# A change to a kernel

A Trainium2 kernel in raw Bass. Each change is traced through the code before it is run; then its result is given, and at the end why.

## The kernel

This version passes the check below. Parts that the changes do not touch are left out, as marked.

~~~python
from contextlib import ExitStack
import concourse.bass as bass
from concourse import mybir
ALU = mybir.AluOpType
ACT = mybir.ActivationFunctionType
F32 = mybir.dt.float32
F32R = mybir.dt.float32r
I32 = mybir.dt.int32
U32 = mybir.dt.uint32
U8 = mybir.dt.uint8
AX = mybir.AxisListType
P = 128
MASK_TERM = -1e-32
SIGMA_EPS = 1e-8
LN_EPS = 1e-5
TOPK_EPS = 1e-6
def gated_block(nc, x, xT, ctx_in, mask, smalls, Wout, bout, w13, w2, out):
    NB, SQ, H = x.shape
    SK = ctx_in.shape[3]
    D = 32
    E, NQ, _, UW = w13.shape
    HC = H // P
    QW = UW // HC // 2
    I = NQ * QW
    IC = I // P
    T = NB * SQ
    KT = -(-SK // P)
    KP = KT * P
    VW = 2 * D
    CAP = -(-T // P) * P
    ROWS = E * CAP + P
    TILES = 2 * T // P + E + 1
    QC = QW // P
    W_UNITS = 2 * NQ + 2
    NO_TOKEN = 1 << 12
    QR = D + E
    O_K, O_V, O_BQ, O_KVB, O_G = HC * QR, HC * QR + HC * D, HC * QR + 2 * HC * D, HC * QR + 2 * HC * D + D, HC * QR + 2 * HC * D + D + 1
    NSM = smalls.shape[1]
    assert NQ * 2 * QW * 4 <= 8192 and 4 * D == P and NSM == O_G + 2
    mask = mask.bitcast(U8).rearrange("(p n) -> p n", p=P)
    es = ExitStack()
    with es:
        def sem(name):
            return es.enter_context(nc.semaphore(name))
        def sb(stack, name, shape, dt=F32):
            return stack.enter_context(nc.sbuf_tensor(name, shape, dt))
        xn2_d = nc.dram_tensor("xn2_d", [T, H], F32).ap()
        lists_d = nc.dram_tensor("lists_d", [ROWS, 2], I32).ap()
        out_rows = out.rearrange("b s d -> (b s) d")
        turnA = es.enter_context(nc.psum_tensor("turnA", [P, 1024], F32))
        turnB = es.enter_context(nc.psum_tensor("turnB", [P, 1024], F32))
        kvp = es.enter_context(nc.psum_tensor("kvp", [P, 1024], F32))
        scp = es.enter_context(nc.psum_tensor("scp", [P, 1024], F32))
        outp = turnA[:, 0:512]
# ... lines 55 to 61 left out
        ident = sb(es, "ident", [P, P])
        ones = sb(es, "ones", [P, P])
        stage13 = sb(es, "stage13", [P, NQ, HC, 2 * QW])
        stage2 = sb(es, "stage2", [P, IC, H])
        w13h = sb(es, "w13h", [P, NQ, HC, 2 * QW], F32R)
        w13l = sb(es, "w13l", [P, NQ, HC, 2 * QW], F32R)
        first_tile = sb(es, "first_tile", [1, E + 1], I32)
        last_tile = sb(es, "last_tile", [1, E + 1], I32)
        tile_row = sb(es, "tile_row", [1, TILES], I32)
        a = ExitStack()
        NC, NX, NT = 3, 6, 3
        ctx_t = [sb(a, f"ctx_t{i}", [P, HC, SK]) for i in range(NC)]
        x_t = [sb(a, f"x_t{i}", [SQ, H]) for i in range(NX)]
# ... lines 75 to 86 left out
        headT = sb(a, "headT", [P, SQ])
        x2 = [sb(a, f"x2{i}", [SQ, H]) for i in range(2)]
        xn2 = [sb(a, f"xn2{i}", [SQ, H]) for i in range(2)]
        sm = sb(a, "sm", [P, NSM])
        wqr = sb(a, "wqr", [P, HC, VW + E])
        wraw = sb(a, "wraw", [P, H])
        wsum = sb(a, "wsum", [P, H])
        wsumT = sb(a, "wsumT", [P, HC, P])
        wx9 = sb(a, "wx9", [P, E + 1])
        inv_h = sb(a, "inv_h", [P, P])
        sel = sb(a, "sel", [P, D])
        g_t = sb(a, "g_t", [P, 2])
# ... lines 99 to 138 left out
        a.close()
        w2h = sb(es, "w2h", [P, IC, H], F32R)
        w2l = sb(es, "w2l", [P, IC, H], F32R)
        xg = sb(es, "xg", [P, H])
        xTh = sb(es, "xTh", [P, HC, P], F32R)
        xTl = sb(es, "xTl", [P, HC, P], F32R)
        sg = [sb(es, f"sg{i}", [P, QW]) for i in range(2)]
        h_t = sb(es, "h_t", [P, NQ, QW])
        hTh = sb(es, "hTh", [P, NQ, QC * P], F32R)
        hTl = sb(es, "hTl", [P, NQ, QC * P], F32R)
        yw = sb(es, "yw", [P, H])
        ent_next = sb(es, "ent_next", [P, 2], I32)
        ent_now = sb(es, "ent_now", [P, 2], I32)
        ent = sb(es, "ent", [P, 2], I32)
        gidx = sb(es, "gidx", [P, 1], I32)
        names = """x_in0 x_in1 x_in2 x_in3 x_in4 x_in5 xT_in0 xT_in1 xT_in2 ctx_in0 ctx_in1 ctx_in2 small_in wout_in bout_in mask_in
        lists_set lists_put0 lists_put1 out_put0 out_put1 xn2_put0 xn2_put1
        ident_made ones_made inv_made sel_made zero_made iotas_made empty_made mask_made emask_made tanh_done tokens_set
        wmean_done wqr_made wraw_zero wsum_done wraw_set wsum_made wsum_turned wsumT_copied wrw_done pick_made wx9_made
        ln1_stat ln1_aggr rstd1 q_done q_scaled q_fixed q_turned qT_copied
        proj_done kv_copied v_turned v_made vsum_set scores_done sstat s_aggr sig_root sig_sum sig_rec sig_ready exp_done
        prob_turned probT_copied head_done head_copied low_done gs_made lg_made out_done x2_ready
# ... lines 161 to 166 left out
        S = {n: sem(n) for n in names}
# ... lines 168 to 172 left out
        ROUNDS = range(-1, NB + 3)
        def live(b):
            return 0 <= b < NB
        def ring(name, n, b):
            return S[f"{name}{b % n}"], 16 * (b // n + 1)
        def unit_of(weights, unit):
            gate_up, down = weights
            if unit < 2 * NQ:
                q, r = unit // 2, unit % 2
                rows = slice(r * HC // 2, (r + 1) * HC // 2)
                return gate_up[:, q, rows, :]
            u = unit - 2 * NQ
            return down[:, u * IC // 2:(u + 1) * IC // 2, :]
# ... lines 186 to 194 left out
        def _(sp):
            def load_x(b):
                sp.dma_start(x_t[b % NX][:], x[b]).then_inc(S[f"x_in{b % NX}"], 16)
            def load_xT(b):
                sp.dma_start(xT_t[b % NT][:], xT[b]).then_inc(S[f"xT_in{b % NT}"], 16)
            def load_ctx(b):
                sp.dma_start(ctx_t[b % NC][:], ctx_in[b]).then_inc(S[f"ctx_in{b % NC}"], 16)
            sp.dma_start(sm[:], smalls).then_inc(S["small_in"], 16)
            load_x(0)
            load_xT(0)
            load_ctx(0)
            sp.dma_start(mask_u[:], mask).then_inc(S["mask_in"], 16)
            load_x(1)
            load_xT(1)
            sp.dma_start(stage2[:, 0:HC, :], Wout.rearrange("(c p) n -> p c n", p=P)).then_inc(S["wout_in"], 16)
            sp.wait_ge(S["wraw_zero"], 1)
            for r in range(2):
                sp.dma_start(wraw[VW * r + D:VW * r + D + 1, :], bout.rearrange("(o d) -> o d", o=1)).then_inc(S["bout_in"], 16)
            load_ctx(1)
            load_x(2)
            load_xT(2)
            load_ctx(2)
            sp.wait_ge(S["empty_made"], 1)
            sp.dma_start(lists_d.rearrange("(p r) t -> p r t", p=P), empty[:]).then_inc(S["lists_set"], 16)
            for b in range(3, NB):
                if b >= NX:
                    sp.wait_ge(S["x2_ready"], b - NX + 1)
                load_x(b)
                sp.wait_ge(S["q_done"], b - NT + 1)
                load_xT(b)
                sp.wait_ge(S["proj_done"], b - NC + 1)
                load_ctx(b)
            sp.wait_ge(S["wsum_done"], 1)
            for q in range(NQ):
                sp.dma_start(stage13[:, q, :, :], w13[0, q].rearrange("p (c n) -> p c n", c=HC)).then_inc(S[f"st13_{q}"], 16)
            for u in range(2):
                sp.dma_start(stage2[:, u * IC // 2:(u + 1) * IC // 2, :], w2[0, u].rearrange("p (c n) -> p c n", n=H)
                             ).then_inc(S[f"st2_{u}"], 16)
            sp.wait_ge(S["attn_done"], 4)
            sp.wait_ge(S["gathered"], 16)
            with sp.Fori(1, E) as e:
                for q in range(NQ):
                    sp.wait_ge(S["w_lo"], e * W_UNITS - W_UNITS + 2 * q + 2)
                    sp.dma_start(stage13[:, q, :, :], w13[bass.ds(e, 1), q].rearrange("o p (c n) -> p (o c) n", c=HC)
                                 ).then_inc(S[f"st13_{q}"], 16)
                for u in range(2):
                    sp.wait_ge(S["w_lo"], e * W_UNITS - 1 + u)
                    sp.dma_start(stage2[:, u * IC // 2:(u + 1) * IC // 2, :],
                                 w2[bass.ds(e, 1), u].rearrange("o p (c n) -> p (o c) n", n=H)
                                 ).then_inc(S[f"st2_{u}"], 16)
        @block.tensor
        def _(pe):
# ... lines 247 to 253 left out
            def turn_query(b):
                pe.wait_ge(S["q_fixed"], 2 * (b + 1))
                pe.transpose(qTp, qn[:], ident[0:SQ, 0:SQ]).then_inc(S["q_turned"], 1)
            def project(b):
                pe.wait_ge(*ring("ctx_in", NC, b))
                pe.wait_ge(S["qT_copied"], b + 1)
                for step in range(HC // 2):
                    for k0, k1 in ((0, 512), (512, SK)):
                        for strip in range(4):
                            c = step + HC // 2 * (strip % 2)
                            o = (O_K if strip < 2 else O_V) + c * D
                            mm = pe.matmul(kvp[strip * D:(strip + 1) * D, k0:k1], sm[:, o:o + D],
                                           ctx_t[b % NC][:, c, k0:k1], start=(step == 0), stop=(step == HC // 2 - 1))
                mm.then_inc(S["proj_done"], 1)
            def turn_prob(b):
                pe.wait_ge(S["exp_done"], b + 1)
                if b >= 2:
                    pe.wait_ge(S["hr_done"], 2 * (b - 1))
                for k in range(KT):
                    o = k // 3 * 512 + k % 3 * SQ
                    mm = pe.transpose(turnB[:, o:o + SQ], prob[b % 2][:, k * P:(k + 1) * P], ident[0:SQ, 0:SQ])
                mm.then_inc(S["prob_turned"], 1)
            def turn_values(b):
                pe.wait_ge(S["kv_copied"], b + 1)
                if b >= 2:
                    pe.wait_ge(S["x2_ready"], b - 1)
                for k in range(KT):
                    mm = pe.matmul(vP[:, k * D:(k + 1) * D], kv[b % 2][VW:2 * VW, k * P:(k + 1) * P], sel[VW:2 * VW, :],
                                   start=True, stop=True)
                mm.then_inc(S["v_turned"], 1)
            def scores(b):
                for k0, k1 in ((0, 512), (512, SK)):
                    mm = pe.matmul(scp[0:SQ, k0:k1], qT[b % 2][:], kv[b % 2][0:VW, k0:k1], start=True, stop=True)
                mm.then_inc(S["scores_done"], 1)
            def heads(b):
                pe.wait_ge(S["probT_copied"], b + 1)
                pe.wait_ge(S["v_made"], b + 1)
                pe.wait_ge(S["vsum_set"], b + 1)
                pe.wait_ge(S["q_fixed"], 2 * min(b + 3, NB))
                for step in range(KT // 2):
                    for strip in range(2):
                        k = strip * KT // 2 + step
                        mm = pe.matmul(hd[strip * VW:(strip + 1) * VW, :], vn[b % 2][:, k, :], probT[:, k, :],
                                       start=(step == 0), stop=(step == KT // 2 - 1))
                mm.then_inc(S["head_done"], 1)
            def ranks(b):
                pe.wait_ge(S["both_made"], b + 1)
                pe.wait_ge(S["taken_made"], b + 1)
                pe.matmul(rank, tri[:], both[:], start=True, stop=False)
                pe.matmul(rank, ones[0:SQ, 0:SQ], taken[:, b, :], start=False, stop=True).then_inc(S["rank_done"], 1)
            def outputs(b):
                pe.wait_ge(S["head_copied"], b + 1)
                pe.matmul(l9, headT[:], wx9[:], start=True, stop=True).then_inc(S["low_done"], 1)
                pe.wait_ge(S["v_made"], min(b + 2, NB))
                pe.matmul(outp[0:SQ, :], headT[:], wsum[:], start=True, stop=True).then_inc(S["out_done"], 1)
            def sum_weights():
                pe.wait_ge(S["wout_in"], 16)
                pe.wait_ge(S["v_made"], 1)
                for c in range(HC):
                    for r in range(2):
                        mm = pe.matmul(outp[r * VW:r * VW + D, :], sel[:], stage2[:, c, :], start=(c == 0), stop=(c == HC - 1))
                mm.then_inc(S["wsum_done"], 1)
                pe.wait_ge(S["wsum_made"], 1)
                for c in range(HC):
                    mm = pe.transpose(turnB[:, c * P:(c + 1) * P], wsum[:, c * P:(c + 1) * P], ident[:])
                mm.then_inc(S["wsum_turned"], 1)
                pe.wait_ge(S["wsumT_copied"], 1)
                pe.wait_ge(S["q_fixed"], 4)
                for c in range(HC):
                    mm = pe.matmul(small8[:, 0:E], wsumT[:, c, :], wqr[:, c, VW:VW + E], start=(c == 0), stop=(c == HC - 1))
                mm.then_inc(S["wrw_done"], 1)
                pe.wait_ge(S["wx9_made"], 1)
            pe.wait_ge(S["inv_made"], 1)
            pe.wait_ge(S["small_in"], 16)
            for c in range(HC):
                mm = pe.matmul(small8, inv_h[:], sm[:, c * QR:(c + 1) * QR], start=(c == 0), stop=(c == HC - 1))
            mm.then_inc(S["wmean_done"], 1)
            pe.wait_ge(S["ident_made"], 1)
            pe.wait_ge(S["ones_made"], 1)
            pe.wait_ge(S["sel_made"], 1)
            pe.wait_ge(S["zero_made"], 1)
            pe.wait_ge(S["wqr_made"], 3)
            for i in ROUNDS:
                if live(i):
                    project(i)
                if live(i - 1):
                    turn_prob(i - 1)
                if live(i + 1):
                    query(i + 1)
                if live(i):
                    turn_values(i)
                    scores(i)
                if live(i - 1):
                    heads(i - 1)
                if live(i + 1):
                    turn_query(i + 1)
                if i == 0:
                    sum_weights()
                if live(i - 2):
                    ranks(i - 2)
                if live(i - 1):
                    outputs(i - 1)
            pe.wait_ge(S["taken_made"], NB + 1)
            pe.wait_ge(S["kv_copied"], NB)
            pe.matmul(kvp[0:E, 800:801], taken[:, NB, :], ones[0:SQ, 0:1], start=True, stop=True).then_inc(S["cnt_done"], 1)
# ... lines 359 to 425 left out
        def _(act):
# ... lines 427 to 430 left out
            def softmax_exp(b):
                act.wait_ge(S["sig_ready"], b + 1)
                act.wait_ge(S["scores_done"], b + 1)
                if b >= 2:
                    act.wait_ge(S["prob_turned"], b - 1)
                act.activation(prob[b % 2][:, 0:SK], scp[0:SQ, 0:SK], ACT.Exp, bias=sig[:, 2:3], scale=sig[:, 1:2]
                               ).then_inc(S["exp_done"], 1)
            def copy_kv(b):
                act.wait_ge(S["proj_done"], b + 1)
                if b >= 2:
                    act.wait_ge(S["scores_done"], b - 1)
                act.activation(kv[b % 2][:, 0:SK], kvp[:, 0:SK], ACT.Identity, bias=sm[:, O_KVB:O_KVB + 1]
                               ).then_inc(S["kv_copied"], 1)
            def copy_probT(b):
                act.wait_ge(S["prob_turned"], b + 1)
                if b >= 1:
                    act.wait_ge(S["head_done"], b)
                act.activation(probT[:].rearrange("p (a k) s -> p a (k s)", a=2),
                               turnB[:].rearrange("p (a n) -> p a n", a=2)[:, :, 0:KT // 2 * SQ], ACT.Copy
                               ).then_inc(S["probT_copied"], 1)
            def normalise2(b):
                act.wait_ge(S["nmean2"], b + 1)
                if b >= 2:
                    act.wait_ge(S[f"xn2_put{b % 2}"], 16 * (b // 2))
                act.activation(xn2[b % 2][:], x2[b % 2][:], ACT.Identity, bias=rs2[:, 1:2], scale=rs2[:, 0:1]
                               ).then_inc(S["xn2_ready"], 1)
                act.wait_ge(S["xn2_ready"], b + 1)
                act.dma_start(xn2_d[b * SQ:(b + 1) * SQ, :], xn2[b % 2][:]).then_inc(S[f"xn2_put{b % 2}"], 16)
            def logit_exp(b):
                act.wait_ge(S["nlmax_done"], b + 1)
                if b >= 1:
                    act.wait_ge(S["weight_made"], b)
                act.activation(e8[:], ltop[:], ACT.Exp, bias=rs2[:, 2:3], scale=rs2[:, 0:1], accum_out=e8s[:]
                               ).then_inc(S["lexp_done"], 1)
            def copy_head(b):
                act.wait_ge(S["head_done"], b + 1)
                if b >= 1:
                    act.wait_ge(S["out_done"], b)
                act.activation(headT[:], hd, ACT.Copy).then_inc(S["head_copied"], 1)
            def copy_qT(b):
                act.wait_ge(S["q_turned"], b + 1)
                act.activation(qT[b % 2][:], qTp, ACT.Copy, scale=float(H) ** -0.5).then_inc(S["qT_copied"], 1)
            def wsum_steps():
                act.wait_ge(S["wsum_done"], 1)
                act.wait_ge(S["wraw_zero"], 1)
                for r in range(2):
                    act.activation(wraw[r * VW:r * VW + D, :], outp[r * VW:r * VW + D, :], ACT.Copy).then_inc(S["wraw_set"], 1)
                act.wait_ge(S["wsum_turned"], 1)
                act.activation(wsumT[:].rearrange("p c s -> p (c s)"), turnB[:, 0:HC * P], ACT.Copy).then_inc(S["wsumT_copied"], 1)
            def split_hi(e, unit, last):
                if unit < 2 * NQ and unit % 2 == 0:
                    act.wait_ge(S[f"st13_{unit // 2}"], e * 16 + 16)
                if unit >= 2 * NQ:
                    act.wait_ge(S[f"st2_{unit - 2 * NQ}"], e * 16 + 16)
                if last is not None:
                    if unit < 2 * NQ:
                        act.wait_ge(S["gu_done"], NQ * last + NQ + unit // 2 + 1)
                    else:
                        act.wait_ge(S["y_done"], last + 2)
                dst, src = unit_of((w13h, w2h), unit), unit_of((stage13, stage2), unit)
                act.activation(dst, src, ACT.Copy).then_inc(S["w_hi"], 1)
            for i in ROUNDS:
                if live(i - 1):
                    softmax_exp(i - 1)
                if live(i - 2):
                    act.wait_ge(S["x2_ready"], i - 1)
                    act.dma_start(out[i - 2], x2[i % 2][:]).then_inc(S[f"out_put{i % 2}"], 16)
                if live(i):
                    copy_kv(i)
                if live(i - 1):
                    copy_probT(i - 1)
                if live(i - 2):
                    normalise2(i - 2)
                    logit_exp(i - 2)
                if live(i - 1):
                    copy_head(i - 1)
                if live(i + 1):
                    copy_qT(i + 1)
                if i == 0:
                    wsum_steps()
                if i == NB + 1:
                    for unit in range(0, 2 * NQ):
                        split_hi(0, unit, None)
            act.drain().then_inc(S["attn_done"], 1)
            def x_hi(t):
                act.wait_ge(S["xg_turned"], t + 1)
                act.activation(xTh[:], scp[:, 0:H].rearrange("p (c s) -> p c s", c=HC), ACT.Copy).then_inc(S["xh_done"], 1)
            def silu(t, q):
                act.wait_ge(S["gu_done"], NQ * t + NQ + q + 1)
# ... lines 520 to 568 left out
        def _(dve):
            dve.memset(inv_h[:], 1.0 / H).then_inc(S["inv_made"], 1)
            dve.memset(ones[:], 1.0).then_inc(S["ones_made"], 1)
            dve.memset(wraw[:], 0.0).then_inc(S["wraw_zero"], 1)
            dve.memset(wx9[:], 0.0).then_inc(S["pick_made"], 1)
            dve.wait_ge(S["pick_made"], 1)
            for r in range(2):
                dve.memset(wx9[VW * r + D:VW * r + D + 1, E:E + 1], 1.0).then_inc(S["pick_made"], 1)
            dve.wait_ge(S["ident_made"], 1)
            dve.tensor_reduce(sel[:], ident[:].rearrange("p (j m) -> p m j", m=D), AX.X, ALU.add).then_inc(S["sel_made"], 1)
            def ln1_stats(b):
                dve.wait_ge(*ring("x_in", NX, b))
                dve.bn_stats(bn1[:], x_t[b % NX][:]).then_inc(S["ln1_stat"], 1)
                dve.wait_ge(S["ln1_stat"], b + 1)
                if b >= 2:
                    dve.wait_ge(S["rstd1"], b - 1)
                dve.bn_aggr(ln1[b % 2][:], bn1[:]).then_inc(S["ln1_aggr"], 1)
            def fix_query(b):
                dve.wait_ge(S["q_done"], b + 1)
                dve.wait_ge(S["rstd1"], b + 1)
                if b >= 1:
                    dve.wait_ge(S["q_turned"], b)
                dve.scalar_tensor_tensor(out=qn[:].rearrange("p (r d) -> p r d", r=2), in0=qr[:, 0:VW].rearrange("p (r d) -> p r d", r=2),
                                         scalar=rs1[b % 2][:, 0:1],
                                         in1=sm[0:SQ, O_BQ:O_BQ + D].unsqueeze(1).to_broadcast([SQ, 2, D]),
                                         op0=ALU.mult, op1=ALU.add).then_inc(S["q_fixed"], 1)
                dve.tensor_copy(la[b % 3][:], qr[:, VW:VW + E]).then_inc(S["q_fixed"], 1)
            def make_values(b):
                dve.wait_ge(S["v_turned"], b + 1)
                if b == 0:
                    dve.wait_ge(S["emask_made"], 1)
                    dve.wait_ge(S["zero_made"], 1)
                if b >= 2:
                    dve.wait_ge(S["head_done"], b - 1)
                dve.tensor_tensor(vn[b % 2][:, :, 0:D], vP.rearrange("p (k d) -> p k d", d=D),
                                  emask[:, b, :].unsqueeze(2).to_broadcast([P, KT, D]), ALU.mult).then_inc(S["v_made"], 1)
            def score_stats(b):
                dve.wait_ge(S["scores_done"], b + 1)
                if b >= 1:
                    dve.wait_ge(S["sig_ready"], b)
                half_k = SK // 2
                for j in range(2):
                    dve.bn_stats(bns[:, j, :], scp[0:SQ, j * half_k:(j + 1) * half_k]).then_inc(S["sstat"], 1)
                dve.wait_ge(S["sstat"], 2 * (b + 1))
                dve.bn_aggr(lns[:], bns[:].rearrange("p a b -> p (a b)")).then_inc(S["s_aggr"], 1)
            def finish_sigma(b):
                dve.wait_ge(S["sig_root"], b + 1)
                if b >= 1:
                    dve.wait_ge(S["exp_done"], b)
                dve.tensor_scalar(sig[:, 3:4], sig[:, 0:1], (SK / (SK - 1)) ** 0.5, SIGMA_EPS, ALU.mult, ALU.add).then_inc(S["sig_sum"], 1)
                dve.wait_ge(S["sig_sum"], b + 1)
                dve.reciprocal(sig[:, 1:2], sig[:, 3:4]).then_inc(S["sig_rec"], 1)
                dve.wait_ge(S["sig_rec"], b + 1)
                dve.tensor_scalar(sig[:, 2:3], lns[:, 0:1], sig[:, 1:2], -1.0, ALU.mult, ALU.mult).then_inc(S["sig_ready"], 1)
            def raw_logits(b):
                dve.wait_ge(S["low_done"], b + 1)
                if b >= 1:
                    dve.wait_ge(S["x2_ready"], b)
                dve.reciprocal(gs[:], l9[:, E:E + 1]).then_inc(S["gs_made"], 1)
                dve.wait_ge(S["gs_made"], b + 1)
                dve.scalar_tensor_tensor(out=lg[b % 2][:], in0=l9[:, 0:E], scalar=gs[:, 0:1], in1=la[b % 3][:],
                                         op0=ALU.mult, op1=ALU.add).then_inc(S["lg_made"], 1)
            def choose(b):
                dve.wait_ge(S["lg_made"], b + 1)
                if b >= 1:
                    dve.wait_ge(S["lexp_done"], b)
                    dve.wait_ge(S["nlmax_done"], b)
                dve.max(ltop[:], lg[b % 2][:]).then_inc(S["lmax_done"], 1)
                dve.wait_ge(S["lmax_done"], b + 1)
                dve.max_index(pidx[:], ltop[:], lg[b % 2][:]).then_inc(S["pidx_done"], 1)
                dve.wait_ge(S["pidx_done"], b + 1)
                dve.tensor_copy(idxf[:], pidx[:, 0:2]).then_inc(S["idx_cast"], 1)
                dve.wait_ge(S["idx_cast"], b + 1)
                if b == 0:
                    dve.wait_ge(S["iotas_made"], 1)
                for k in range(2):
                    dve.tensor_scalar(hot[:, k, :], e_num[:], idxf[:, k:k + 1], None, ALU.is_equal).then_inc(S["hot_made"], 1)
                dve.wait_ge(S["hot_made"], 2 * (b + 1))
                if b >= 1:
                    dve.wait_ge(S["rank_done"], b)
                dve.tensor_tensor(both[:], hot[:, 0, :], hot[:, 1, :], ALU.add).then_inc(S["both_made"], 1)
                dve.wait_ge(S["both_made"], b + 1)
                dve.wait_ge(S["taken_made"], b + 1)
                dve.tensor_tensor(taken[:, b + 1, :], taken[:, b, :], both[:], ALU.add).then_inc(S["taken_made"], 1)
            def add_attention(b):
                dve.wait_ge(S["out_done"], b + 1)
                if b >= 2:
                    dve.wait_ge(S[f"out_put{b % 2}"], 16 * (b // 2))
                    dve.wait_ge(S["xn2_ready"], b - 1)
                dve.scalar_tensor_tensor(out=x2[b % 2][:], in0=outp[0:SQ, :], scalar=gs[:, 0:1], in1=x_t[b % NX][:],
                                         op0=ALU.mult, op1=ALU.add).then_inc(S["x2_ready"], 1)
                dve.wait_ge(S["x2_ready"], b + 1)
                dve.bn_stats(bn2[:], x2[b % 2][:]).then_inc(S["ln2_stat"], 1)
                dve.wait_ge(S["ln2_stat"], b + 1)
                if b >= 1:
                    dve.wait_ge(S["nmean2"], b)
                dve.bn_aggr(ln2[:], bn2[:]).then_inc(S["ln2_aggr"], 1)
            def make_places(b):
                dve.wait_ge(S["rank_done"], b + 1)
                for k in range(2):
                    dve.tensor_tensor_reduce(out=hr[:, k, :], in0=rank, in1=hot[:, k, :], scale=1.0,
                                             scalar=0.0, op0=ALU.mult, op1=ALU.add, accum_out=place_f[:, k:k + 1]
                                             ).then_inc(S["hr_done"], 1)
                dve.wait_ge(S["hr_done"], 2 * (b + 1))
                dve.tensor_copy(place[:, b, :], place_f[:]).then_inc(S["place_made"], 1)
            def make_weights(b):
                dve.wait_ge(S["lexp_done"], b + 1)
                dve.tensor_tensor(wgt[:, 0:1], e8[:, 0:1], e8[:, 1:2], ALU.add).then_inc(S["wgt_sum"], 1)
                dve.wait_ge(S["wgt_sum"], b + 1)
                dve.scalar_tensor_tensor(out=wgt[:, 1:2], in0=e8s[:], scalar=TOPK_EPS, in1=wgt[:, 0:1],
                                         op0=ALU.mult, op1=ALU.add).then_inc(S["wgt_eps"], 1)
                dve.wait_ge(S["wgt_eps"], b + 1)
                dve.reciprocal(wgt[:, 2:3], wgt[:, 1:2]).then_inc(S["wgt_rec"], 1)
                dve.wait_ge(S["wgt_rec"], b + 1)
                if b == 0:
                    dve.wait_ge(S["tokens_set"], 1)
                dve.tensor_scalar(entry[:, b, :, 1].bitcast(F32), e8[:, 0:2], wgt[:, 2:3], g_t[0:SQ, 1:2], ALU.mult, ALU.mult
                                  ).then_inc(S["weight_made"], 1)
            def split_lo(e, unit):
                dve.wait_ge(S["w_hi"], e * W_UNITS + unit + 1)
                lo, raw, hi = (unit_of(w, unit) for w in ((w13l, w2l), (stage13, stage2), (w13h, w2h)))
                dve.tensor_tensor(lo, raw, hi.bitcast(F32), ALU.subtract).then_inc(S["w_lo"], 1)
            def wsum_steps():
                dve.wait_ge(S["wraw_set"], 2)
                dve.wait_ge(S["bout_in"], 32)
                dve.wait_ge(S["tanh_done"], 1)
                dve.tensor_scalar(wsum[:], wraw[:], g_t[:, 0:1], None, ALU.mult).then_inc(S["wsum_made"], 1)
                dve.wait_ge(S["wrw_done"], 1)
                dve.wait_ge(S["pick_made"], 3)
                dve.tensor_copy(wx9[:, 0:E], small8[:, 0:E]).then_inc(S["wx9_made"], 1)
            dve.wait_ge(S["wmean_done"], 1)
            dve.wait_ge(S["small_in"], 16)
            raw = sm[:, 0:HC * QR].rearrange("p (c n) -> p c n", c=HC)
# ... lines 702 to 704 left out
            dve.tensor_tensor(wqr[:, :, VW:VW + E], raw[:, :, D:QR], small8[:, D:QR].unsqueeze(1).to_broadcast([P, HC, E]),
                              ALU.subtract).then_inc(S["wqr_made"], 1)
            ln1_stats(0)
            for i in ROUNDS:
                if live(i - 2):
                    choose(i - 2)
                    add_attention(i - 2)
                if live(i + 1):
                    fix_query(i + 1)
                if live(i):
                    make_values(i)
                if live(i + 2):
                    ln1_stats(i + 2)
                if live(i):
                    score_stats(i)
                if i == 0:
                    wsum_steps()
                if live(i - 2):
                    make_places(i - 2)
                    make_weights(i - 2)
                if live(i - 1):
                    raw_logits(i - 1)
                if live(i):
                    finish_sigma(i)
                if i == NB + 1:
                    for unit in range(0, 2):
                        split_lo(0, unit)
            dve.wait_ge(S["cnt_done"], 1)
            dve.wait_ge(S["iotas_made"], 1)
            dve.tensor_tensor(nt[:, 0:1], kvp[0:E, 800:801], e_offf[:], ALU.add).then_inc(S["nt_f"], 1)
            dve.wait_ge(S["nt_f"], 1)
            dve.tensor_copy(cnt_i[:, 0:1], nt[:, 0:1]).then_inc(S["cnt_int"], 1)
# ... lines 737 to 747 left out
            dve.wait_ge(S["nt_f"], 2)
            dve.tensor_scalar(past[:], t_num[:], ncum[:, 0:1], nt[:, 2:3], ALU.is_ge, ALU.mult).then_inc(S["past_made"], 1)
            dve.wait_ge(S["tilerow_done"], 1)
            dve.scalar_tensor_tensor(out=tile_row[:], in0=t_num[0:1, :], scalar=float(P), in1=scp[0:1, 0:TILES],
                                     op0=ALU.mult, op1=ALU.add).then_inc(S["tiles_ready"], 1)
            for unit in range(2, 2 * NQ):
                split_lo(0, unit)
            dve.drain().then_inc(S["attn_done"], 1)
            dve.sem_inc(S["gu_done"], NQ)
            dve.sem_inc(S["h_done"], NQ)
            dve.sem_inc(S["ht_done"], NQ)
# ... lines 759 to 809 left out
        def _(pool):
            steps = [0]
            def link(ins):
                steps[0] += 1
                ins.then_inc(S["pool_w"], 1)
                pool.wait_ge(S["pool_w"], steps[0])
# ... lines 816 to 820 left out
            def norm1(b):
                pool.wait_ge(S["ln1_aggr"], b + 1)
                if b >= 2:
                    pool.wait_ge(S["q_fixed"], 2 * (b - 1))
                link(pool.tensor_scalar(ve[:, 0:1], ln1[b % 2][:, 1:2], LN_EPS, None, ALU.add))
                pool.tensor_tensor(rs1[b % 2][:], ve[:, 0:1], half[:, 0:1], ALU.pow).then_inc(S["rstd1"], 1)
            def norm2(b):
                pool.wait_ge(S["ln2_aggr"], b + 1)
                if b >= 1:
                    pool.wait_ge(S["xn2_ready"], b)
                    pool.wait_ge(S["lexp_done"], b)
                link(pool.tensor_scalar(ve[:, 1:2], ln2[:, 1:2], LN_EPS, None, ALU.add))
                pool.tensor_tensor(rs2[:, 0:1], ve[:, 1:2], half[:, 0:1], ALU.pow).then_inc(S["rstd2"], 1)
                pool.wait_ge(S["rstd2"], b + 1)
                pool.tensor_scalar(rs2[:, 1:2], ln2[:, 0:1], rs2[:, 0:1], -1.0, ALU.mult, ALU.mult).then_inc(S["nmean2"], 1)
                pool.wait_ge(S["lmax_done"], b + 1)
                pool.tensor_scalar(rs2[:, 2:3], ltop[:, 0:1], rs2[:, 0:1], -1.0, ALU.mult, ALU.mult).then_inc(S["nlmax_done"], 1)
# ... lines 838 to 842 left out
            def scatter(b):
                pool.wait_ge(S["place_made"], b + 1)
                pool.wait_ge(S["weight_made"], b + 1)
                pool.wait_ge(S["lists_set"], 16)
                for k in range(2):
                    if b >= 1:
                        pool.wait_ge(S[f"lists_put{k}"], 16 * b)
                    pool.indirect_dma_start(lists_d, bass.IndirectOffsetOnAxis(place[:, b, k:k + 1], 0),
                                            entry[:, b, k, :], None).then_inc(S[f"lists_put{k}"], 16)
            def mark_sums(b):
                if b == 0:
                    pool.wait_ge(S["emask_made"], 1)
                if b >= 2:
                    pool.wait_ge(S["head_done"], b - 1)
                pool.tensor_copy(vn[b % 2][:, :, D:D + 1], emask[:, b, :].unsqueeze(2)).then_inc(S["vsum_set"], 1)
            norm1(0)
            for j in range(2):
                link(pool.memset(kv[j][:, SK:KP], 0.0))
                link(pool.memset(prob[j][:, SK:KP], 0.0))
                link(pool.memset(vn[j][:, :, D:VW], 0.0))
            pool.memset(headT[:], 0.0).then_inc(S["zero_made"], 1)
            pool.wait_ge(S["mask_in"], 16)
            pool.tensor_scalar(mask_f[:], mask_u[:], MASK_TERM, None, ALU.mult).then_inc(S["mask_made"], 1)
            for i in ROUNDS:
                if live(i - 2):
                    norm2(i - 2)
                if live(i - 3):
                    scatter(i - 3)
                if live(i + 2):
                    norm1(i + 2)
                if live(i):
                    mark_sums(i)
# ... lines 875 to 896 left out
                    pool.sem_inc(S["iotas_made"], 1)
            for k in range(2):
                pool.wait_ge(S[f"lists_put{k}"], 16 * NB)
                pool.wait_ge(S[f"xn2_put{k}"], 16 * NB // 2)
                pool.wait_ge(S[f"out_put{k}"], 16 * NB // 2)
            pool.drain().then_inc(S["attn_done"], 1)
            pool.wait_ge(S["attn_done"], 4)
            def hold(s, value):
                pool.wait_ge(s, value)
                pool.sem_inc(S["pool_held"], 1)
            def fetch(t):
                row = pool.value_load(tile_row[0:1, bass.ds(t, 1)], min_val=0, max_val=ROWS - P)
                pool.dma_start(ent_next[:], lists_d[bass.ds(row, P), :]).then_inc(S["list_in"], 16)
                hold(S["list_in"], 16 * t + 16)
                pool.tensor_scalar(gidx[:], ent_next[:, 0:1], float(T - 1), None, ALU.min).then_inc(S["gidx_made"], 1)
                hold(S["gidx_made"], t + 1)
                pool.indirect_dma_start(xg[:], None, xn2_d, bass.IndirectOffsetOnAxis(gidx[:], 0)).then_inc(S["gathered"], 16)
            def entries_stay(t):
                pool.tensor_copy(ent_now[:], ent_next[:]).then_inc(S["ent_kept"], 1)
                hold(S["ent_kept"], t + 1)
# ... lines 917 to 923 left out
                                        ).then_inc(S["y_added"], 16)
                pool.wait_ge(S["y_added"], 16 * t + 16)
                pool.sem_inc(S["yw_free"], 1)
            pool.wait_ge(S["tiles_ready"], 1)
            fetch(0)
            entries_stay(0)
            hold(S["xg_turned"], 1)
            fetch(1)
# ... lines 932 to 940 left out
_INS = ["x", "ctx_1024", "mask_BxS2_bk0", "g_xattn", "g_ffn", "L0_xattn_Wq", "L0_xattn_bq", "L0_xattn_Wk", "L0_xattn_bk",
        "L0_xattn_Wv", "L0_xattn_bv", "L0_xattn_Wout", "L0_xattn_bout", "L0_ffn_router_w", "L0_ffn_w13", "L0_ffn_w2"]
def kernel(**inputs):
# ... lines 944 to 949 left out
    def rows(w):
        return w.reshape(4, 128, -1).transpose(1, 0, 2)
# ... lines 952 to 974 left out
    for name, a in laid.items():
        a = _np.ascontiguousarray(a)
        arrays[f"in_{name}_dram"] = a
        args.append(nc.dram_tensor(f"in_{name}_dram", a.shape, _mybir.dt.from_np(a.dtype), kind="ExternalInput").ap())
    shape = tuple(xs.shape)
    args.append(nc.dram_tensor("out_0_dram", shape, _mybir.dt.float32, kind="ExternalOutput").ap())
# ... lines 981 to 984 left out
~~~

## The check

Each version is built for the chip and then run in the instruction-level simulator with its race detector on. The run must end, and the outputs must be finite and agree with the reference within bounds. A version can fail by a data race, a semaphore race, a deadlock, NaN or inf, wrong values, a read of memory that it has not written, or a refusal by the build. The simulator fills memory that was never written with NaN and refuses most reads of bytes that still belong to an earlier tile. The race detector takes semaphore waits and drains, with what follows from them, as order. Queue order serves between TensorE's matmuls and transposes, except in the row-tile case below; on another engine it does not order a compute instruction's write after an earlier compute instruction's read, whatever the distance. It also counts as data races, when nothing orders them, two engines on one PSUM bank and 32-partition quadrant, reads included; two matmuls from different row tiles of one tiling mode into one bank and quadrant; and two Pool instructions in which different Q7 cores both read or both write the same 16 partitions, the cores being counted from each operand's start partition. A wait on an engine's compute instruction covers its earlier compute instructions. Most reads of SBUF or PSUM bytes last written under another tensor's name are refused, padding included.

## Change 1, to the kernel above

~~~diff
--- before.py
+++ after.py
@@ -68,6 +68,9 @@
         first_tile = sb(es, "first_tile", [1, E + 1], I32)
         last_tile = sb(es, "last_tile", [1, E + 1], I32)
         tile_row = sb(es, "tile_row", [1, TILES], I32)
+        xg = sb(es, "xg", [P, H])
+        ent_next = sb(es, "ent_next", [P, 2], I32)
+        gidx = sb(es, "gidx", [P, 1], I32)
         a = ExitStack()
         NC, NX, NT = 3, 6, 3
         ctx_t = [sb(a, f"ctx_t{i}", [P, HC, SK]) for i in range(NC)]
@@ -89,7 +92,7 @@
         xn2 = [sb(a, f"xn2{i}", [SQ, H]) for i in range(2)]
         sm = sb(a, "sm", [P, NSM])
         wqr = sb(a, "wqr", [P, HC, VW + E])
-        wraw = sb(a, "wraw", [P, H])
+        bout_r = sb(a, "bout_r", [1, H])
         wsum = sb(a, "wsum", [P, H])
         wsumT = sb(a, "wsumT", [P, HC, P])
         wx9 = sb(a, "wx9", [P, E + 1])
@@ -139,7 +142,6 @@
         a.close()
         w2h = sb(es, "w2h", [P, IC, H], F32R)
         w2l = sb(es, "w2l", [P, IC, H], F32R)
-        xg = sb(es, "xg", [P, H])
         xTh = sb(es, "xTh", [P, HC, P], F32R)
         xTl = sb(es, "xTl", [P, HC, P], F32R)
         sg = [sb(es, f"sg{i}", [P, QW]) for i in range(2)]
@@ -147,14 +149,12 @@
         hTh = sb(es, "hTh", [P, NQ, QC * P], F32R)
         hTl = sb(es, "hTl", [P, NQ, QC * P], F32R)
         yw = sb(es, "yw", [P, H])
-        ent_next = sb(es, "ent_next", [P, 2], I32)
         ent_now = sb(es, "ent_now", [P, 2], I32)
         ent = sb(es, "ent", [P, 2], I32)
-        gidx = sb(es, "gidx", [P, 1], I32)
         names = """x_in0 x_in1 x_in2 x_in3 x_in4 x_in5 xT_in0 xT_in1 xT_in2 ctx_in0 ctx_in1 ctx_in2 small_in wout_in bout_in mask_in
         lists_set lists_put0 lists_put1 out_put0 out_put1 xn2_put0 xn2_put1
         ident_made ones_made inv_made sel_made zero_made iotas_made empty_made mask_made emask_made tanh_done tokens_set
-        wmean_done wqr_made wraw_zero wsum_done wraw_set wsum_made wsum_turned wsumT_copied wrw_done pick_made wx9_made
+        wmean_done wqr_made wout_added wsum_done wsum_made wsum_turned wsumT_copied wrw_done pick_made wx9_made
         ln1_stat ln1_aggr rstd1 q_done q_scaled q_fixed q_turned qT_copied
         proj_done kv_copied v_turned v_made vsum_set scores_done sstat s_aggr sig_root sig_sum sig_rec sig_ready exp_done
         prob_turned probT_copied head_done head_copied low_done gs_made lg_made out_done x2_ready
@@ -206,11 +206,9 @@
             sp.dma_start(mask_u[:], mask).then_inc(S["mask_in"], 16)
             load_x(1)
             load_xT(1)
+            sp.dma_start(bout_r[:], bout.rearrange("(o d) -> o d", o=1)).then_inc(S["bout_in"], 16)
+            load_ctx(1)
             sp.dma_start(stage2[:, 0:HC, :], Wout.rearrange("(c p) n -> p c n", p=P)).then_inc(S["wout_in"], 16)
-            sp.wait_ge(S["wraw_zero"], 1)
-            for r in range(2):
-                sp.dma_start(wraw[VW * r + D:VW * r + D + 1, :], bout.rearrange("(o d) -> o d", o=1)).then_inc(S["bout_in"], 16)
-            load_ctx(1)
             load_x(2)
             load_xT(2)
             load_ctx(2)
@@ -275,6 +273,10 @@
                 mm.then_inc(S["prob_turned"], 1)
             def turn_values(b):
                 pe.wait_ge(S["kv_copied"], b + 1)
+                if b == 0:
+                    pe.wait_ge(S["zero_made"], 1)
+                if b == 1:
+                    pe.wait_ge(S["wsumT_copied"], 1)
                 if b >= 2:
                     pe.wait_ge(S["x2_ready"], b - 1)
                 for k in range(KT):
@@ -290,6 +292,8 @@
                 pe.wait_ge(S["v_made"], b + 1)
                 pe.wait_ge(S["vsum_set"], b + 1)
                 pe.wait_ge(S["q_fixed"], 2 * min(b + 3, NB))
+                if b >= 1:
+                    pe.wait_ge(S["lg_made"], b)
                 for step in range(KT // 2):
                     for strip in range(2):
                         k = strip * KT // 2 + step
@@ -305,24 +309,28 @@
                 pe.wait_ge(S["head_copied"], b + 1)
                 pe.matmul(l9, headT[:], wx9[:], start=True, stop=True).then_inc(S["low_done"], 1)
                 pe.wait_ge(S["v_made"], min(b + 2, NB))
+                if b >= 1:
+                    pe.wait_ge(S["x2_ready"], b)
                 pe.matmul(outp[0:SQ, :], headT[:], wsum[:], start=True, stop=True).then_inc(S["out_done"], 1)
             def sum_weights():
-                pe.wait_ge(S["wout_in"], 16)
+                pe.wait_ge(S["wout_added"], 3)
+                pe.wait_ge(S["bout_in"], 16)
                 pe.wait_ge(S["v_made"], 1)
-                for c in range(HC):
-                    for r in range(2):
-                        mm = pe.matmul(outp[r * VW:r * VW + D, :], sel[:], stage2[:, c, :], start=(c == 0), stop=(c == HC - 1))
+                for r in range(2):
+                    pe.matmul(outp[r * VW:r * VW + D, :], sel[:], stage2[:, HC, :], start=True, stop=True)
+                    mm = pe.matmul(outp[r * VW + D:(r + 1) * VW, :], ident[0:1, 0:D], bout_r[:], start=True, stop=True)
                 mm.then_inc(S["wsum_done"], 1)
+            def turn_weights():
                 pe.wait_ge(S["wsum_made"], 1)
                 for c in range(HC):
-                    mm = pe.transpose(turnB[:, c * P:(c + 1) * P], wsum[:, c * P:(c + 1) * P], ident[:])
+                    mm = pe.transpose(outp[:, c * P:(c + 1) * P], wsum[:, c * P:(c + 1) * P], ident[:])
                 mm.then_inc(S["wsum_turned"], 1)
+            def route_weights():
                 pe.wait_ge(S["wsumT_copied"], 1)
-                pe.wait_ge(S["q_fixed"], 4)
+                pe.wait_ge(S["q_fixed"], 6)
                 for c in range(HC):
                     mm = pe.matmul(small8[:, 0:E], wsumT[:, c, :], wqr[:, c, VW:VW + E], start=(c == 0), stop=(c == HC - 1))
                 mm.then_inc(S["wrw_done"], 1)
-                pe.wait_ge(S["wx9_made"], 1)
             pe.wait_ge(S["inv_made"], 1)
             pe.wait_ge(S["small_in"], 16)
             for c in range(HC):
@@ -331,11 +339,12 @@
             pe.wait_ge(S["ident_made"], 1)
             pe.wait_ge(S["ones_made"], 1)
             pe.wait_ge(S["sel_made"], 1)
-            pe.wait_ge(S["zero_made"], 1)
             pe.wait_ge(S["wqr_made"], 3)
             for i in ROUNDS:
                 if live(i):
                     project(i)
+                if i == 1:
+                    turn_weights()
                 if live(i - 1):
                     turn_prob(i - 1)
                 if live(i + 1):
@@ -343,12 +352,15 @@
                 if live(i):
                     turn_values(i)
                     scores(i)
+                if i == 0:
+                    sum_weights()
+                if i == 1:
+                    route_weights()
+                    pe.wait_ge(S["wx9_made"], 1)
                 if live(i - 1):
                     heads(i - 1)
                 if live(i + 1):
                     turn_query(i + 1)
-                if i == 0:
-                    sum_weights()
                 if live(i - 2):
                     ranks(i - 2)
                 if live(i - 1):
@@ -470,13 +482,16 @@
             def copy_qT(b):
                 act.wait_ge(S["q_turned"], b + 1)
                 act.activation(qT[b % 2][:], qTp, ACT.Copy, scale=float(H) ** -0.5).then_inc(S["qT_copied"], 1)
-            def wsum_steps():
+            def scale_weights():
                 act.wait_ge(S["wsum_done"], 1)
-                act.wait_ge(S["wraw_zero"], 1)
-                for r in range(2):
-                    act.activation(wraw[r * VW:r * VW + D, :], outp[r * VW:r * VW + D, :], ACT.Copy).then_inc(S["wraw_set"], 1)
+                act.wait_ge(S["tanh_done"], 1)
+                act.activation(wsum[:], outp, ACT.Copy, scale=g_t[:, 0:1]).then_inc(S["wsum_made"], 1)
+            def copy_turned_weights():
                 act.wait_ge(S["wsum_turned"], 1)
-                act.activation(wsumT[:].rearrange("p c s -> p (c s)"), turnB[:, 0:HC * P], ACT.Copy).then_inc(S["wsumT_copied"], 1)
+                act.activation(wsumT[:].rearrange("p c s -> p (c s)"), outp, ACT.Copy).then_inc(S["wsumT_copied"], 1)
+            def store_x2(b):
+                act.wait_ge(S["x2_ready"], b + 1)
+                act.dma_start(out[b], x2[b % 2][:]).then_inc(S[f"out_put{b % 2}"], 16)
             def split_hi(e, unit, last):
                 if unit < 2 * NQ and unit % 2 == 0:
                     act.wait_ge(S[f"st13_{unit // 2}"], e * 16 + 16)
@@ -492,26 +507,30 @@
             for i in ROUNDS:
                 if live(i - 1):
                     softmax_exp(i - 1)
-                if live(i - 2):
-                    act.wait_ge(S["x2_ready"], i - 1)
-                    act.dma_start(out[i - 2], x2[i % 2][:]).then_inc(S[f"out_put{i % 2}"], 16)
                 if live(i):
+                    if live(i - 2):
+                        store_x2(i - 2)
                     copy_kv(i)
+                if i == 1:
+                    copy_turned_weights()
                 if live(i - 1):
                     copy_probT(i - 1)
+                if i == NB:
+                    copy_head(i - 1)
                 if live(i - 2):
+                    if i >= NB:
+                        store_x2(i - 2)
                     normalise2(i - 2)
                     logit_exp(i - 2)
-                if live(i - 1):
+                if live(i - 1) and i < NB:
                     copy_head(i - 1)
+                if i == 0:
+                    scale_weights()
                 if live(i + 1):
                     copy_qT(i + 1)
-                if i == 0:
-                    wsum_steps()
-                if i == NB + 1:
-                    for unit in range(0, 2 * NQ):
-                        split_hi(0, unit, None)
             act.drain().then_inc(S["attn_done"], 1)
+            for unit in range(0, 2 * NQ):
+                split_hi(0, unit, None)
             def x_hi(t):
                 act.wait_ge(S["xg_turned"], t + 1)
                 act.activation(xTh[:], scp[:, 0:H].rearrange("p (c s) -> p c s", c=HC), ACT.Copy).then_inc(S["xh_done"], 1)
@@ -569,7 +588,6 @@
         def _(dve):
             dve.memset(inv_h[:], 1.0 / H).then_inc(S["inv_made"], 1)
             dve.memset(ones[:], 1.0).then_inc(S["ones_made"], 1)
-            dve.memset(wraw[:], 0.0).then_inc(S["wraw_zero"], 1)
             dve.memset(wx9[:], 0.0).then_inc(S["pick_made"], 1)
             dve.wait_ge(S["pick_made"], 1)
             for r in range(2):
@@ -597,7 +615,6 @@
                 dve.wait_ge(S["v_turned"], b + 1)
                 if b == 0:
                     dve.wait_ge(S["emask_made"], 1)
-                    dve.wait_ge(S["zero_made"], 1)
                 if b >= 2:
                     dve.wait_ge(S["head_done"], b - 1)
                 dve.tensor_tensor(vn[b % 2][:, :, 0:D], vP.rearrange("p (k d) -> p k d", d=D),
@@ -688,11 +705,13 @@
                 dve.wait_ge(S["w_hi"], e * W_UNITS + unit + 1)
                 lo, raw, hi = (unit_of(w, unit) for w in ((w13l, w2l), (stage13, stage2), (w13h, w2h)))
                 dve.tensor_tensor(lo, raw, hi.bitcast(F32), ALU.subtract).then_inc(S["w_lo"], 1)
-            def wsum_steps():
-                dve.wait_ge(S["wraw_set"], 2)
-                dve.wait_ge(S["bout_in"], 32)
-                dve.wait_ge(S["tanh_done"], 1)
-                dve.tensor_scalar(wsum[:], wraw[:], g_t[:, 0:1], None, ALU.mult).then_inc(S["wsum_made"], 1)
+            def add_wout():
+                dve.wait_ge(S["wout_in"], 16)
+                for j in range(2):
+                    dve.tensor_tensor(stage2[:, HC + j, :], stage2[:, 2 * j, :], stage2[:, 2 * j + 1, :], ALU.add).then_inc(S["wout_added"], 1)
+                dve.wait_ge(S["wout_added"], 2)
+                dve.tensor_tensor(stage2[:, HC, :], stage2[:, HC, :], stage2[:, HC + 1, :], ALU.add).then_inc(S["wout_added"], 1)
+            def copy_low_weights():
                 dve.wait_ge(S["wrw_done"], 1)
                 dve.wait_ge(S["pick_made"], 3)
                 dve.tensor_copy(wx9[:, 0:E], small8[:, 0:E]).then_inc(S["wx9_made"], 1)
@@ -706,6 +725,8 @@
                               ALU.subtract).then_inc(S["wqr_made"], 1)
             ln1_stats(0)
             for i in ROUNDS:
+                if i == NB + 1:
+                    break
                 if live(i - 2):
                     choose(i - 2)
                     add_attention(i - 2)
@@ -713,22 +734,26 @@
                     fix_query(i + 1)
                 if live(i):
                     make_values(i)
+                if i == 0:
+                    add_wout()
                 if live(i + 2):
                     ln1_stats(i + 2)
                 if live(i):
                     score_stats(i)
-                if i == 0:
-                    wsum_steps()
+                if i == 1:
+                    copy_low_weights()
                 if live(i - 2):
                     make_places(i - 2)
+                if live(i):
+                    finish_sigma(i)
+                if live(i - 2) and i < NB:
                     make_weights(i - 2)
                 if live(i - 1):
                     raw_logits(i - 1)
-                if live(i):
-                    finish_sigma(i)
-                if i == NB + 1:
-                    for unit in range(0, 2):
-                        split_lo(0, unit)
+            choose(NB - 1)
+            make_weights(NB - 2)
+            add_attention(NB - 1)
+            make_places(NB - 1)
             dve.wait_ge(S["cnt_done"], 1)
             dve.wait_ge(S["iotas_made"], 1)
             dve.tensor_tensor(nt[:, 0:1], kvp[0:E, 800:801], e_offf[:], ALU.add).then_inc(S["nt_f"], 1)
@@ -750,9 +775,10 @@
             dve.wait_ge(S["tilerow_done"], 1)
             dve.scalar_tensor_tensor(out=tile_row[:], in0=t_num[0:1, :], scalar=float(P), in1=scp[0:1, 0:TILES],
                                      op0=ALU.mult, op1=ALU.add).then_inc(S["tiles_ready"], 1)
-            for unit in range(2, 2 * NQ):
+            make_weights(NB - 1)
+            dve.drain().then_inc(S["attn_done"], 1)
+            for unit in range(0, 2 * NQ):
                 split_lo(0, unit)
-            dve.drain().then_inc(S["attn_done"], 1)
             dve.sem_inc(S["gu_done"], NQ)
             dve.sem_inc(S["h_done"], NQ)
             dve.sem_inc(S["ht_done"], NQ)
@@ -845,8 +871,6 @@
                 pool.wait_ge(S["weight_made"], b + 1)
                 pool.wait_ge(S["lists_set"], 16)
                 for k in range(2):
-                    if b >= 1:
-                        pool.wait_ge(S[f"lists_put{k}"], 16 * b)
                     pool.indirect_dma_start(lists_d, bass.IndirectOffsetOnAxis(place[:, b, k:k + 1], 0),
                                             entry[:, b, k, :], None).then_inc(S[f"lists_put{k}"], 16)
             def mark_sums(b):
@@ -860,14 +884,16 @@
                 link(pool.memset(kv[j][:, SK:KP], 0.0))
                 link(pool.memset(prob[j][:, SK:KP], 0.0))
                 link(pool.memset(vn[j][:, :, D:VW], 0.0))
-            pool.memset(headT[:], 0.0).then_inc(S["zero_made"], 1)
+            pool.sem_inc(S["zero_made"], 1)
             pool.wait_ge(S["mask_in"], 16)
             pool.tensor_scalar(mask_f[:], mask_u[:], MASK_TERM, None, ALU.mult).then_inc(S["mask_made"], 1)
             for i in ROUNDS:
-                if live(i - 2):
+                if live(i - 2) and i <= NB:
                     norm2(i - 2)
                 if live(i - 3):
                     scatter(i - 3)
+                if i == NB + 1:
+                    norm2(i - 2)
                 if live(i + 2):
                     norm1(i + 2)
                 if live(i):
@@ -897,16 +923,19 @@
                     pool.sem_inc(S["iotas_made"], 1)
             for k in range(2):
                 pool.wait_ge(S[f"lists_put{k}"], 16 * NB)
-                pool.wait_ge(S[f"xn2_put{k}"], 16 * NB // 2)
-                pool.wait_ge(S[f"out_put{k}"], 16 * NB // 2)
-            pool.drain().then_inc(S["attn_done"], 1)
-            pool.wait_ge(S["attn_done"], 4)
             def hold(s, value):
                 pool.wait_ge(s, value)
                 pool.sem_inc(S["pool_held"], 1)
             def fetch(t):
                 row = pool.value_load(tile_row[0:1, bass.ds(t, 1)], min_val=0, max_val=ROWS - P)
                 pool.dma_start(ent_next[:], lists_d[bass.ds(row, P), :]).then_inc(S["list_in"], 16)
+                gather(t)
+            def fetch_first():
+                pool.dma_start(ent_next[:], lists_d[0:P, :]).then_inc(S["list_in"], 16)
+                for k in range(2):
+                    pool.wait_ge(S[f"xn2_put{k}"], 16 * NB // 2)
+                gather(0)
+            def gather(t):
                 hold(S["list_in"], 16 * t + 16)
                 pool.tensor_scalar(gidx[:], ent_next[:, 0:1], float(T - 1), None, ALU.min).then_inc(S["gidx_made"], 1)
                 hold(S["gidx_made"], t + 1)
@@ -924,8 +953,12 @@
                                         ).then_inc(S["y_added"], 16)
                 pool.wait_ge(S["y_added"], 16 * t + 16)
                 pool.sem_inc(S["yw_free"], 1)
+            fetch_first()
+            for k in range(2):
+                pool.wait_ge(S[f"out_put{k}"], 16 * NB // 2)
+            pool.drain().then_inc(S["attn_done"], 1)
+            pool.wait_ge(S["attn_done"], 4)
             pool.wait_ge(S["tiles_ready"], 1)
-            fetch(0)
             entries_stay(0)
             hold(S["xg_turned"], 1)
             fetch(1)
~~~

### Trace

1. The hunks in order.
- `xg`, `ent_next`, `gidx` move ahead of stack `a`.
- `wraw` becomes `bout_r` [1, H].
- `wraw_zero` and `wraw_set` go; `wout_added` arrives.
- SP loads bout once, and ctx 1 before Wout.
- `turn_values` gains `zero_made` and `wsumT_copied`; `heads` gains `lg_made`; `outputs` gains `x2_ready`.
- `sum_weights` splits in three. Transposes move from turnB to `outp`, and positions in rounds 0 and 1 change.
- ACT scales `wsum` from PSUM, moves the stores, `copy_head` and `split_hi`.
- DVE adds Wout chunks in `stage2`, moves `finish_sigma` ahead of `raw_logits`, reorders the tail and moves its drain.
- Pool drops the `lists_put` waits and the headT memset, moves the last `norm2`, and gathers tile 0 before `attn_done`.

2. Weight sum values. DVE forms chunks 0+1 into slot HC and 2+3 into HC+1, waits `wout_added` 2, then adds both into HC. PE waits 3 and reads `stage2[:, HC, :]`. `sel` then sums partitions of equal residue mod 32, giving the old total. `ident[0:1, 0:D]` against `bout_r` gives bout on row D of each half and zeros on the other 31 rows, as `wraw` held. Four writes cover partitions 0-31, 32-63, 64-95, 96-127, so each `start=True` clears only its own quadrant. The K=1 and K=128 matmuls never meet in one bank and quadrant.

3. Does slot HC+1 exist? With HC = 4 (the `rows` helper reshapes to 4 chunks), IC must be at least 6. `NQ * 2 * QW * 4 <= 8192` allows IC up to 8, but the weight shape is not printed. This stays open. Expert 0's w2 load reuses stage2 only after `wsum_done`, which follows the DVE adds and the PE reads.

4. The `outp` bank. Round 0: `turn_values(0)`, then `sum_weights` waits `v_made` 1. ACT reads `outp` into `wsum` after `wsum_done` and `tanh_done`. Round 1: `turn_weights` waits `wsum_made` 1 and writes 4 × 128 = 512 columns; ACT copies them. `turn_values(1)` waits `wsumT_copied` 1. `outputs(0)` waits `v_made` 2. For b = NB-1, `outputs` now waits `x2_ready` NB-1, which covers `add_attention(NB-2)` although `copy_head` moved ahead of `normalise2`. The bank is ordered throughout.

5. Deadlock in rounds 0 and 1? PE in round 0 issues query(1), `turn_values(0)` and `scores(0)` before waiting for `wout_added`. DVE reaches `add_wout` after `fix_query(1)` and `make_values(0)`, both fed. ACT runs `scale_weights` before `copy_qT(1)`, and PE issues `turn_query(1)` after `sum_weights`, so they match. Round 1: route waits `q_fixed` 6, from `fix_query(2)`, fed by query(2) issued earlier. `copy_low_weights` follows `score_stats(1)`, fed by `scores(1)`, issued before route. PE then waits `wx9_made`. No cycle.

6. `small8` is written after `q_fixed` 6, and PE stops for `wx9_made` before `heads(0)`. The next writer in that bank is therefore ordered after DVE's read.

7. Does moving `finish_sigma` lose an order? Formerly `turn_prob(i-1)` waited `exp_done` i, hence `sig_ready` i, hence `raw_logits(i-2)`, which stood before `finish_sigma(i-1)` on DVE. Now it stands after. `heads(i-1)` is covered by `lg_made` i-1, also in the last round. But `query(i+1)` comes between. `heads` waits on `q_fixed` and on `lg_made`, which suggests that qr and l9 share the hd bank; then query(3) in round 2 could meet `raw_logits(0)` reading l9. The printed waits before it are `ctx_in2`, `qT_copied` 3 and `exp_done` 2, and none covers that read. The later `x2_ready` in `turn_values(2)` would, but comes after the query. The body of `query` and the PSUM placement (lines 55 to 61, 247 to 253) are left out. If `query` has its own wait this closes. It remains the main doubt.

8. `la` slots: `fix_query(i+1)` rewrites the slot that `raw_logits(i-2)` read, three rounds apart. `choose(i-2)` waits `lg_made` i-1 first, so it closes.

9. DVE tail. `choose(NB-1)` waits `lexp_done` and `nlmax_done` NB-1, from round NB of ACT and Pool. `make_weights(NB-2)` reads e8 before `logit_exp(NB-1)`, which waits `weight_made` NB-1. `add_attention(NB-1)` feeds Pool's `norm2(NB-1)`, which now follows `scatter(NB-2)`; that scatter needs `weight_made` NB-1, already issued ahead. `make_weights(NB-1)` waits for `lexp_done` NB, which hangs on none of the later DVE work. `make_places(NB-2)` ran before `hot` is rewritten. No cycle.

10. ACT tail. `copy_head(NB-1)` at round NB waits `out_done` NB-1 and `head_done` NB. PE's `heads(NB-1)` needs `copy_probT`, issued just before it. x2 stores keep their `x2_ready` waits, and slot reuse waits `out_put`.

11. Removed zeroing. `zero_made` is raised after six linked memsets, each waited through `pool_w`. PE waits for it before reading the kv padding. headT is written whole by `copy_head` before use, since the two head strips fill 128 partitions. `make_values` writes columns 0:D, disjoint from the memset's D:VW.

12. Scatters without the mutual wait. Rows are distinct places, sources are distinct `entry` slices, and the k = 0 and k = 1 scatters were unordered already. The only waits left on these semaphores take the full 16*NB, so an early engine completion cannot satisfy them. The Trainium skill's DMA page warns that in-flight DMAs sharing a semaphore make partial counts useless; a full total is sound.

13. Early fetch. `lists_d[0:P]` is read after all scatters. xn2_d is gathered after both `xn2_put` totals. `xg`, `ent_next` and `gidx` no longer overlay stack `a`, so no attention tile is overwritten or named differently. Row 0 matches `tile_row` for t = 0 if expert 0 holds a token. The out_put wait and Pool's drain still precede `attn_done`.

14. Early `attn_done` on ACT and DVE: the split units 0..2NQ-1 touch only stage13, w13h and w13l, all outside `a`. w2h and w2l are not among them. The `w_hi` to `w_lo` order holds.

15. Operands. `ACT.Copy` with a [P, 1] SBUF scale reads PSUM and writes SBUF; the Trainium skill's ScalarE page allows pointer scales. The DVE adds take SBUF inputs from partition 0. Space grows by about 2 KiB in the attention phase, which is small.

16. Weighing. No certain fault appears. The riskiest new access is `query` against the l9 read (a possible race), with stage2's slot count second. The added `lg_made` and `x2_ready` waits cover exactly the orders that the moves break elsewhere, so a pass is more likely than a data race.

Verdict before the run: it passes the check (chance of passing: 68 in 100).

### Result

The version passed the check. It also gave the right result on a Trainium2 chip.

## Why change 1 passed

A near version failed with a semaphore race:

~~~text
SemaphoreRace: Pool (I-2544) increments semaphore 207:attn_done from 4 to 5 and is not ordered after SP (I-102)'s wait for it >= 4, which can be met by PE (I-705) (incremented it to 1), Activation (I-1115) (incremented it to 2), DVE (I-1984) (incremented it to 3), Activation (I-1128) (incremented it to 4) and also by Activation (I-1115) (incremented it to 2), DVE (I-1984) (incremented it to 3), Activation (I-1128) (incremented it to 4) and this update: on hardware the wait may pass after either.
~~~

From that version to this one:

~~~diff
--- before.py
+++ after.py
@@ -532,5 +532,4 @@
             for unit in range(0, 2 * NQ):
                 split_hi(0, unit, None)
-            act.drain().then_inc(S["attn_done"], 1)
             def x_hi(t):
                 act.wait_ge(S["xg_turned"], t + 1)
~~~

The change moves the drains that raise `attn_done`, and SP and Pool each wait for it to reach at least 4. In this version each engine raises it once. The printed raises are `act.drain().then_inc(S["attn_done"], 1)` before `split_hi`, DVE's drain after `make_weights(NB - 1)`, and Pool's drain after `fetch_first()` and the `out_put` waits. PE's raise is left out, but the message names one (I-705). The total is 4, so `sp.wait_ge(S["attn_done"], 4)` needs all four engines.

The near version kept a second ACT drain after the `split_hi` loop, making 5. The message lists two Activation increments, I-1115 and I-1128; the second is the extra drain, which comes later in the code. SP's wait could then be met by PE, ACT, DVE, ACT without Pool, or by ACT, DVE, ACT, Pool without PE. That is the race reported. Deleting the extra drain removes both choices.

The rule behind the message: an increment that a wait does not count, but that can replace one it counts, must be ordered after the wait or after the increments that the wait counted. In the kernel before the change the one printed ACT drain followed `split_hi`; the change puts it ahead. DVE's drain likewise moves ahead of its `split_lo` loop. The split units 0 to 2*NQ-1 touch only `stage13`, `w13h` and `w13l`, allocated outside stack `a`, so ending the attention phase before them is sound.

The trace in hindsight. One detail is false. Step 8 puts `fix_query(i+1)` three rounds after `raw_logits(i-2)`, but `raw_logits(i-2)` runs in round i-1 and `fix_query(i+1)` in round i, so they are one round and three batches apart. Its conclusion stands, because `choose(i-2)` waits for `lg_made` i-1 ahead of the rewrite. Steps 13 and 14 decided most: the early drains leave only splits outside stack `a`, and Pool's `out_put` wait and drain still precede its raise. What they lack is the count of `attn_done` raises against the wait for 4, which is where the near version broke.

Steps 6 and 7 rested on left-out PSUM placement, and 7 also on the body of `query`; the run reported no race there. Step 3's open slot count is settled as large enough, since the run accepted `stage2[:, HC + 1, :]`. On step 13's condition "if expert 0 holds a token": an empty expert 0 is not run.

To carry over. When a change moves a drain that raises a counted phase semaphore, list every raise by engine and check that the total equals the value waited for, or that each further raise is ordered after the wait or after the raises that it counted, so that no engine's second raise can replace another engine's.
